# A change to a kernel

A Trainium2 kernel in raw Bass. Each change is traced through the code before it is run; then its result is given, and at the end why.

## The inputs

From the reference program:

~~~python
kernel_name = 'mk_adj_ffn_d1_adj_r2_f2d2fd'
~~~

The reference program's inputs, by name, type and shape:

~~~text
x: float32 [10000, 128]
adj: float32 [10000, 10000]
L0_gnn_item_feat: float32 [10000, 128]
L0_gnn_W_item: float32 [128, 128]
L0_gnn_b_item: float32 [128]
L0_gnn_W_user: float32 [128, 128]
L0_gnn_b_user: float32 [128]
L0_ffn_W_ih: float32 [512, 128]
L0_ffn_W_hh: float32 [512, 128]
L0_ffn_b_ih: float32 [512]
L0_ffn_b_hh: float32 [512]
L0_ffn_W_lin: float32 [2, 128]
L0_ffn_b_lin: float32 [2]
L0_ffn_fw_att: float32 [1, 128]
L0_ffn_bw_att: float32 [1, 128]
~~~

## The kernel

This version passes the check below. Parts that the changes do not touch are left out, as marked.

~~~python
from contextlib import ExitStack
import concourse.bass as bass
from concourse import mybir
P = 128
N = 10000
HID = 128
NB = 20
BW = N // NB
CH = N // P
TAIL = N - CH * P
PIECES = 20
SIZES = [CH // PIECES + (r < CH % PIECES) for r in range(PIECES)]
STARTS = [sum(SIZES[:r]) for r in range(PIECES)]
MAXC = max(SIZES)
RAW = 4
CUT = 4
HALF = 2
HALVES = 2 * PIECES
LAST = PIECES - 1
assert PIECES % RAW == 0 and HALVES % CUT == 0 and SIZES[LAST] < MAXC == 2 * HALF
SUB = 4
SW = BW // SUB
QUADS = (CH + 1 + 3) // 4
AHEAD = 3
PARTS = (0, 1, 4, 8, 12, 16, QUADS)
EPS = 1e-5
K = 250
L = N // K
W = L
STEPS = W + L
KG = K // 2
HL = L // 2
PAIRS = L // 2
SLOTS = K + 1
WHOLE = BW // L
assert BW - WHOLE * L == HL
OUTS = 25
OW = N // OUTS
HANDOVER_TOL = 2.0 ** -19
assert K * L == N and OW % L == 0 and L % 8 == 0 and OW >= 3 * L
Z_BANK = (0, 2)
T_BANK = (4, 5)
D_BANK = (6, 7)
AT = dict(relu=1, x1=2, bias=2, rows2=3, stats2=4, pair2=5, eps2=6, scale2=7, norm2=8, back2=9, out2=10,
          rows1=12, stats1=13, pair1=14, eps1=15, scale1=16, norm1=17, back1=18, out1=19,
          store=9, load=11, wx=10)
def program(nc, xT, itemT, adj_main, adj_tail, w_itemT, b_item, w_userT, b_user, w_ihT, w_hhT,
            b_ih, b_hh, w_linT, b_lin, fw, bw, out):
    f32 = mybir.dt.float32
    f32r = mybir.dt.float32r
    i32 = mybir.dt.int32
    ALU = mybir.AluOpType
    ACT = mybir.ActivationFunctionType
    ds = bass.ds
    x1_dram = nc.dram_tensor("x1_copy", (P, N), f32).ap()
    ctx = ExitStack()
    with ctx:
        def sb(name, shape, dt=f32, where=ctx):
            return where.enter_context(nc.sbuf_tensor(name, shape, dt))
        def pb(name, shape, where=ctx):
            return where.enter_context(nc.psum_tensor(name, shape, f32))
        def sem(name):
            return ctx.enter_context(nc.semaphore(name))
        u = sb("u", [P, L * SLOTS])
        centre = sb("centre", [P, P])
        ident = sb("ident", [P, P])
        ones = sb("ones", [P, P])
# ... lines 68 to 79 left out
        thr = sb("thr", [P, 1])
# ... lines 81 to 83 left out
        dfb = sb("dfb", [P, 1])
        mbw = sb("mbw", [P, 1])
        okmin = sb("okmin", [P, 1])
        flag = sb("flag", [P, 1], i32)
        total = sb("total", [P, 1])
        first = ExitStack()
# ... lines 90 to 115 left out
        x1 = sb("x1", [P, N])
        y = sb("y", [P, N])
        hist = sb("hist", [P, L, K])
        C = sb("C", [P, K])
# ... lines 120 to 125 left out
        gh = sb("gh", [P, 2, 2, K])
        mgh = sb("mgh", [P, 2, 2, K])
        run = sb("run", [P, 2, 2, K])
# ... lines 129 to 133 left out
        h_head = sb("h_head", [P, L])
        gh_head = sb("gh_head", [P, L])
        cum_head = sb("cum_head", [P, L + 1])
        y_head = sb("y_head", [P, L])
        cum = sb("cum", [P, K + 1])
        shift = sb("shift", [P, K])
        g_gt = sb("g_gt", [P, 4])
        g_fc = sb("g_fc", [P, 1])
        g_ig = sb("g_ig", [P, 1])
        g_tanh = sb("g_tanh", [P, 1])
        g_C = sb("g_C", [P, 1])
        g_H = sb("g_H", [P, 1])
        g_gh = sb("g_gh", [P, BW])
        g_cum = sb("g_cum", [P, BW + 1])
        psZ = pb("psZ", [P, 8, 512])
# ... lines 149 to 162 left out
        dfb_ready = sem("dfb_ready")
# ... lines 164 to 186 left out
        t0_ready = [sem("t0_a"), sem("t0_b")]
        t1_ready = [sem("t1_a"), sem("t1_b")]
# ... lines 189 to 197 left out
        head_steps = sem("head_steps")
        d_ready = sem("d_ready")
        gated = sem("gated")
        run_ready = sem("run_ready")
        run_reset = sem("run_reset")
        mgh_ready = sem("mgh_ready")
        run_c_ready = sem("run_c_ready")
        base_ready = sem("base_ready")
        own_ready = sem("own_ready")
        y_ready = sem("y_ready")
        check = sem("check")
        ok_sum = sem("ok_sum")
        flag_ready = sem("flag_ready")
        cum_ready = sem("cum_ready")
# ... lines 212 to 221 left out
        g_end = sem("g_end")
        g_restored = sem("g_restored")
        total_ready = sem("total_ready")
        shift_ready = sem("shift_ready")
        out_ready_v = sem("out_ready_v")
        out_ready_p = sem("out_ready_p")
        head_out = sem("head_out")
        out_done = sem("out_done")
        def cols(c0, n=1):
            return slice(c0 * BW, (c0 + n) * BW)
        def half_cols(r, h):
            n = HALF if h == 0 else SIZES[r] - HALF + (r == LAST)
            return n * BW, h * HALF * BW
        def by_pool(f):
            return f % 3 == 2
        def chunks_of(t, a, b):
            return t[:, a * L:b * L].rearrange("p (k l) -> p k l", l=L)
        def shift_of(a, b):
            return shift[:, a:b].unsqueeze(2).to_broadcast([P, b - a, L])
        def by_step(l0, l1, s0, s1):
            return u[:, :].rearrange("p (l s) -> p l s", s=SLOTS)[:, l0:l1, s0:s1]
        def zb(g, bank):
            return psZ[:, Z_BANK[g] + bank, 0:2 * KG]
        def tb(g, j, n=1):
            return psZ[:, T_BANK[g], j * KG:(j + n) * KG]
        def group(t, g):
            return t[:, g * KG:(g + 1) * KG]
        block = ctx.enter_context(nc.Block())
        @block.sync
        def _(sp):
            def load_items(i):
                c0, c1 = 4 * PARTS[i] * P, min(4 * PARTS[i + 1] * P, N)
                sp.dma_start(u[:, L + c0:L + c1], itemT[:, c0:c1]).then_inc(item_in[i], 16)
            load_items(0)
            load_items(1)
            def load_block(j, wait=True, move=True, prefetch=True, items={}):
                for r in range(PIECES):
                    if wait or r >= RAW:
                        sp.wait_ge(lo_ready, HALVES * j + 2 * (r - RAW + 1))
                    sp.dma_start(raw[:, r % RAW, 0:SIZES[r] * BW],
                                 adj_main[j, :, STARTS[r] * BW:(STARTS[r] + SIZES[r]) * BW])\
                        .then_inc(raw_in[r % RAW], 16)
                    if r == LAST:
                        sp.dma_start(raw[0:TAIL, r % RAW, SIZES[r] * BW:(SIZES[r] + 1) * BW], adj_tail[j])\
                            .then_inc(raw_in[r % RAW], 16)
                    for i in items.get(r, ()):
                        load_items(i)
                    if move and r == AT["store"]:
                        sp.wait_ge(x1_ready, j)
                        sp.dma_start(x1_dram[:, ds((j - 1) * BW, BW)], xb[:, (j + 1) % 2, :])\
                            .then_inc(x1_stored, 16)
                    if move and prefetch and r == AT["load"]:
                        sp.wait_ge(x1_stored, 16 * j)
                        sp.wait_ge(ln_rows, 2 * j + 1)
                        sp.dma_start(xb[:, (j + 1) % 2, :], xT[:, ds((j + 1) * BW, BW)]).then_inc(xb_in, 16)
            load_block(0, wait=False, move=False, items={0: (2,), 2: (3,), 3: (4, 5)})
            with nc.sync.Fori(1, NB - 1) as j:
                load_block(j)
            load_block(NB - 1, prefetch=False)
            sp.wait_ge(x1_ready, NB)
            sp.wait_ge(x1_stored, 16 * (NB - 1))
            sp.dma_start(x1_dram[:, cols(NB - 1)], xb[:, (NB - 1) % 2, :]).then_inc(x1_stored, 16)
            sp.wait_ge(x1_stored, 16 * NB)
            sp.wait_ge(u_ready, NB)
            sp.dma_start(x1[:, :], x1_dram).then_inc(x1_back, 16)
            by_v = by_p = 0
            for f in range(OUTS):
                if f == 0:
                    sp.wait_ge(head_out, 4)
                if by_pool(f):
                    by_p += 1
                    sp.wait_ge(out_ready_p, by_p)
                else:
                    by_v += 1
                    sp.wait_ge(out_ready_v, by_v)
                sp.dma_start(out[:, f * OW:(f + 1) * OW], y[:, f * OW:(f + 1) * OW]).then_inc(out_done, 16)
            sp.wait_ge(out_done, 16 * OUTS)
        @block.gpsimd
        def _(pool):
            pool.memset(ident[:, :], 0.0).then_inc(const_ready, 1)
            pool.memset(centre[:, :], -1.0 / HID).then_inc(const_ready, 1)
            pool.memset(ones[:, :], 1.0).then_inc(const_ready, 1)
            pool.memset(minus_half[:, :], -0.5).then_inc(const_ready, 1)
            pool.memset(inv_rows[:, :], 1.0 / HID).then_inc(const_ready, 1)
# ... lines 306 to 310 left out
            def inv_std(m):
                pool.wait_ge(ln_eps, m + 1)
                pool.tensor_tensor(rstd[:, :], var[:, :], minus_half[0:SW, :].to_broadcast([SW, SUB]),
                                   ALU.pow).then_inc(ln_rstd, 1)
# ... lines 315 to 336 left out
            def steps_of(t, i):
                return t[:, ds(2 * i, 2), :]
            def write_y(i, par):
                pool.wait_ge(run_c_ready, i + 1)
                pool.wait_ge(own_ready, i + 1)
                rows = y[:, :].rearrange("p (k l) -> p l k", l=L)[:, ds(2 * i, 2), :]
                pool.tensor_tensor(rows, own[:, par, :, :], run_c[:, par, :, :], ALU.add).then_inc(y_ready, 1)
            def sums(i, par, reset=False):
                pool.wait_ge(gated, i + 1)
                if reset:
                    pool.memset(run[:, par, 0, 0:3:2], 0.0).then_inc(run_reset, 1)
                    pool.wait_ge(run_reset, 1)
                pool.tensor_tensor(run[:, par, 1, :], run[:, par, 0, :], gh[:, par, 0, :], ALU.add)\
                    .then_inc(run_ready, 1)
                pool.wait_ge(run_ready, 2 * i + 2)
                if not (isinstance(i, int) and i == 0):
                    pool.wait_ge(run_c_ready, i)
                pool.tensor_tensor(run[:, 1 - par, 0, :], run[:, par, 1, :], gh[:, par, 1, :], ALU.add)\
                    .then_inc(run_ready, 1)
                if not (isinstance(i, int) and i == 0):
                    write_y(i - 1, 1 - par)
                rows = x1[:, :].rearrange("p (k l) -> p l k", l=L)[:, ds(2 * i, 2), :]
                pool.tensor_tensor(base[:, :, :], hist[:, ds(2 * i, 2), :], rows, ALU.add).then_inc(base_ready, 1)
                pool.wait_ge(base_ready, i + 1)
                pool.wait_ge(mgh_ready, i + 1)
                pool.tensor_tensor(own[:, par, :, :], base[:, :, :], mgh[:, par, :, :], ALU.add).then_inc(own_ready, 1)
                pool.wait_ge(own_ready, i + 1)
                pool.wait_ge(run_ready, 2 * i + 3)
            sums(0, 0)
            sums(1, 1)
            with nc.gpsimd.Fori(1, PAIRS // 4) as i:
                sums(2 * i, 0)
                sums(2 * i + 1, 1)
            pool.wait_ge(h_ready[0], W + HL)
            pool.tensor_copy(cap_h[:, 1:2], hist[:, HL - 1, 0:1]).then_inc(cap_h_ready, 1)
            pool.tensor_copy(cap_h[:, 0:1], hist[:, HL - 1, 2:3]).then_inc(cap_h_ready, 1)
            sums(PAIRS // 2, 0, reset=True)
            sums(PAIRS // 2 + 1, 1)
            with nc.gpsimd.Fori(PAIRS // 4 + 1, PAIRS // 2) as i:
                sums(2 * i, 0)
                sums(2 * i + 1, 1)
            write_y(PAIRS - 1, 1)
            pool.wait_ge(y_ready, PAIRS)
            pool.wait_ge(shift_ready, 1)
            for f in range(1, OUTS):
                if by_pool(f):
                    a, b = f * OW // L, (f + 1) * OW // L
                    pool.tensor_tensor(chunks_of(y, a, b), chunks_of(y, a, b), shift_of(a, b), ALU.add)\
                        .then_inc(out_ready_p, 1)
        @block.scalar
        def _(act):
            act.dma_start(wi[:, :], w_itemT).then_inc(wi_in, 16)
            act.dma_start(bi[:, :], b_item[0:1, :].to_broadcast([P, HID])).then_inc(wi_in, 16)
            act.dma_start(xb[:, 0, :], xT[:, cols(0)]).then_inc(x_in[0], 16)
            act.dma_start(wx[:, :], w_ihT).then_inc(wx_in, 16)
# ... lines 392 to 396 left out
            act.dma_start(wl[:, :], w_linT).then_inc(w_in, 16)
            act.dma_start(bl[:, :], b_lin[0:1, :].to_broadcast([P, 2])).then_inc(w_in, 16)
            act.dma_start(fwc[:, :], fw).then_inc(w_in, 16)
            act.dma_start(bwc[:, :], bw).then_inc(w_in, 16)
            act.dma_start(xb[:, 1, :], xT[:, cols(1)]).then_inc(x_in[1], 16)
            def relu(j):
                act.wait_ge(halves_done, HALVES * (j + 1))
                nc.scalar.activation(rl[:, :], psG[:, j % 2, 0:BW], ACT.Relu, bias=bu[:, 0:1])\
                    .then_inc(relu_done, 1)
            def normalise(m):
                act.wait_ge(ln_scale, m + 1)
                for s in range(SUB):
                    last = nc.scalar.activation(normed[0:SW, s * HID:(s + 1) * HID], psT[0:SW, s * HID:(s + 1) * HID],
                                                ACT.Identity, bias=shift_rows[:, s:s + 1], scale=rstd[:, s:s + 1])
                last.then_inc(ln_normed, 1)
            def out_v(m):
                act.wait_ge(ln_back, m + 1)
                nc.scalar.activation(v[:, :], psV[:, 0:BW], ACT.Copy).then_inc(v_ready, 1)
            def out_u(m, odd, pair):
                act.wait_ge(ln_back, m + 1)
                a, b = (HL, BW) if odd else (0, WHOLE * L)
                first = 1 + WHOLE + odd if odd else 1
                steps = u[:, :].rearrange("p (l s) -> p s l", s=SLOTS)
                nc.scalar.activation(steps[:, ds(first + 2 * BW // L * pair, WHOLE), :],
                                     psV[:, a:b].rearrange("p (s l) -> p s l", l=L), ACT.Copy, bias=1.0)
                half, a = (slice(HL, L), 0) if odd else (slice(0, HL), WHOLE * L)
                nc.scalar.activation(steps[:, ds(1 + WHOLE + 2 * BW // L * pair, 1), half],
                                     psV[:, a:a + HL].unsqueeze(1), ACT.Copy, bias=1.0).then_inc(u_ready, 1)
            def split_hi(j, r, h, wait=True):
                s = 2 * r + h
                n, at = half_cols(r, h)
                per_block = PIECES // RAW + (r % RAW == LAST % RAW)
                arrived = 16 * (per_block * j + r // RAW + 1 + (r == LAST))
                if h == 0:
                    act.wait_ge(raw_in[r % RAW], arrived)
                if wait or s >= CUT:
                    act.wait_ge(halves_done, HALVES * j + (s - CUT + 1))
                nc.scalar.activation(a_hi[:, s % CUT, 0:n], raw[:, r % RAW, at:at + n], ACT.Copy)\
                    .then_inc(hi_ready, 1)
# ... lines 436 to 453 left out
            def item_hi_part(q):
                act.wait_ge(item_sum, q + 1)
                n = min(4, CH + 1 - 4 * q) * HID
                src = u[:, L + 4 * q * P:L + 4 * q * P + n] if q < QUADS - 1 else sq[:, 0:n]
                nc.scalar.activation(item_hi[:, 4 * q * HID:4 * q * HID + n], src, ACT.Copy)\
                    .then_inc(item_hi_ready, 1)
# ... lines 460 to 469 left out
            def gates(n, g):
                act.wait_ge(z0_ready[g], n + 1)
                nc.scalar.activation(tb(g, 0, 2), zb(g, 0), ACT.Tanh).then_inc(t0_ready[g], 1)
                act.wait_ge(z1_ready[g], n + 1)
                nc.scalar.activation(go[:, g, :], zb(g, 1), ACT.Tanh).then_inc(t1_ready[g], 1)
            def cell_tanh(n, g):
                act.wait_ge(c_ready[g], n + 1)
                nc.scalar.activation(tb(g, 3), group(C, g), ACT.Tanh, scale=0.5).then_inc(th_ready[g], 1)
            def scale_gated(i, par):
                act.wait_ge(gated, i + 1)
                if not (isinstance(i, int) and i < 2):
                    act.wait_ge(own_ready, i - 1)
                nc.scalar.activation(mgh[:, par, :, :], gh[:, par, :, :], ACT.Copy, scale=mbw[:, 0:1])\
                    .then_inc(mgh_ready, 1)
            def scale_run(i, par):
                act.wait_ge(run_ready, 2 * i + 2)
                if not (isinstance(i, int) and i < 2):
                    act.wait_ge(y_ready, i - 1)
                nc.scalar.activation(run_c[:, par, :, :], run[:, par, :, :], ACT.Copy, scale=dfb[:, 0:1])\
                    .then_inc(run_c_ready, 1)
            def lstm(n, extra=None):
                gates(n, 0)
                gates(n, 1)
                cell_tanh(n, 0)
                if extra is not None:
                    extra()
                cell_tanh(n, 1)
            def lstm_pair(i, par):
                lstm(W + 2 * i + 3, lambda: scale_gated(i, par))
                lstm(W + 2 * i + 4, lambda: scale_run(i, par))
            act.wait_ge(u_ready, NB)
            act.wait_ge(dfb_ready, 1)
            with nc.scalar.Fori(0, W // 4) as i:
                for r in range(4):
# ... lines 504 to 507 left out
            lstm_pair(1, 1)
            with nc.scalar.Fori(1, PAIRS // 2 - 1) as i:
                lstm_pair(2 * i, 0)
                lstm_pair(2 * i + 1, 1)
            lstm(STEPS - 1, lambda: scale_gated(PAIRS - 2, 0))
            scale_run(PAIRS - 2, 0)
            scale_gated(PAIRS - 1, 1)
            scale_run(PAIRS - 1, 1)
            act.wait_ge(flag_ready, 1)
            redo = act.value_load(flag[0:1, 0:1], min_val=0, max_val=1)
            with act.If(redo > 0):
                with nc.scalar.Fori(0, N) as t:
                    act.wait_ge(g_z, t + 1)
                    nc.scalar.activation(g_gt[:, :], psZ[:, 0, 0:4], ACT.Tanh).then_inc(g_t, 1)
                    act.wait_ge(g_c, t + 1)
                    nc.scalar.activation(g_tanh[:, :], g_C[:, :], ACT.Tanh, scale=0.5).then_inc(g_th, 1)
        @block.tensor
        def _(pe):
            def to_rows(m, par):
                if not (isinstance(m, int) and m == 0):
                    pe.wait_ge(ln_normed, m)
                for s in range(SUB):
                    last = pe.transpose(psT[0:SW, s * HID:(s + 1) * HID], xb[:, par, s * SW:(s + 1) * SW], ident[:, :])
                last.then_inc(ln_rows, 1)
            def to_columns(m, reader=None, count=0):
                pe.wait_ge(ln_normed, m + 1)
                if reader is not None:
                    pe.wait_ge(reader, count)
                for s in range(SUB):
                    last = pe.transpose(psV[:, s * SW:(s + 1) * SW], normed[0:SW, s * HID:(s + 1) * HID],
                                        ident[0:SW, 0:SW])
                last.then_inc(ln_back, 1)
            def body(j, par, has2=True, has1=True, items=False):
                bank = psG[:, par, 0:BW]
                for r in range(PIECES):
# ... lines 543 to 610 left out
            def from_input(n, g, row, late=0, wait=True, alone=False):
                cols_in = u[:, ds(row * SLOTS + late + g * KG, KG)]
                for bank in range(2):
                    if wait:
                        pe.wait_ge((t0_ready, t1_ready)[bank][g], n)
                    for j in range(2):
                        q = 2 * bank + j
                        last = pe.matmul(zb(g, bank)[:, j * KG:(j + 1) * KG], wx[:, q * HID:(q + 1) * HID], cols_in,
                                         start=(j == 0), stop=alone, skip_group_check=True)
                    if alone:
                        last.then_inc((z0_ready, z1_ready)[bank][g], 1)
            def from_state(n, g, row):
                pe.wait_ge(h_ready[g], n)
                for bank in range(2):
                    for j in range(2):
                        q = 2 * bank + j
                        last = pe.matmul(zb(g, bank)[:, j * KG:(j + 1) * KG], wh[:, q * HID:(q + 1) * HID],
                                         hist[:, row, g * KG:(g + 1) * KG], start=False, stop=True,
                                         skip_group_check=True)
                    last.then_inc((z0_ready, z1_ready)[bank][g], 1)
            def logits(row, par, half):
                pe.matmul(psZ[:, D_BANK[par], half * K:(half + 1) * K], wd[:, :], hist[:, row, :],
                          start=True, stop=True).then_inc(d_ready, 1)
            def lstm(n, row, next_row, late=0):
                from_state(n, 0, row)
                from_state(n, 1, row)
                for g in range(2):
                    from_input(n + 1, g, next_row, late)
            def lstm_pair(i, par, more=True):
                for half in range(2):
                    n = W + 2 * i + half + 1
                    from_state(n, 0, 2 * i + half)
                    from_state(n, 1, 2 * i + half)
                    if half == 0 and not (isinstance(i, int) and i < 2):
                        pe.wait_ge(gated, i - 1)
                    logits(2 * i + half, par, half)
                    if more or half == 0:
                        for g in range(2):
                            from_input(n + 1, g, 2 * i + half + 2, 1)
# ... lines 650 to 667 left out
            pe.wait_ge(head_h, 1)
            pe.matmul(psZ[:, D_BANK[1], 0:L], wd[:, :], h_head[:, :], start=True, stop=True).then_inc(head_d, 1)
            lstm_pair(0, 0)
            pe.wait_ge(head_steps, 1)
            lstm_pair(1, 1)
            with nc.tensor.Fori(1, PAIRS // 4 - 1) as i:
# ... lines 674 to 678 left out
                lstm_pair(2 * i + 1, 1)
            lstm_pair(PAIRS - 2, 0)
            from_state(STEPS - 1, 0, L - 2)
            from_state(STEPS - 1, 1, L - 2)
            pe.wait_ge(gated, PAIRS - 2)
            logits(L - 2, 1, 0)
            pe.wait_ge(h_ready[0], STEPS)
            pe.wait_ge(h_ready[1], STEPS)
            logits(L - 1, 1, 1)
            pe.wait_ge(check, 5)
            pe.wait_ge(t0_ready[0], STEPS)
            pe.matmul(psZ[:, 0, 0:1], ones[:, :], okmin[:, :], start=True, stop=True).then_inc(ok_sum, 1)
            pe.wait_ge(flag_ready, 1)
            redo = pe.value_load(flag[0:1, 0:1], min_val=0, max_val=1)
            with pe.If(redo > 0):
                pe.wait_ge(g_restored, 2)
                with nc.tensor.Fori(0, K) as k:
                    with nc.tensor.Fori(0, L) as l:
                        pe.wait_ge(g_h, k * L + l + 1)
                        for q in range(4):
                            pe.matmul(psZ[:, 0, q:q + 1], wx[:, q * HID:(q + 1) * HID],
                                      u[:, ds(l * SLOTS + k + 1, 1)], start=True, stop=False)
                            last = pe.matmul(psZ[:, 0, q:q + 1], wh[:, q * HID:(q + 1) * HID], g_H[:, :],
                                             start=False, stop=True)
                        last.then_inc(g_z, 1)
                pe.wait_ge(g_hist, N)
                with nc.tensor.Fori(0, NB) as f:
# ... lines 706 to 709 left out
        def _(dve):
            def stats(m):
                dve.wait_ge(ln_rows, m + 1)
                for s in range(SUB):
                    dve.bn_stats(moments[:, s, :], psT[0:SW, s * HID:(s + 1) * HID]).then_inc(ln_moments, 1)
            def pair_up(m):
                dve.wait_ge(ln_moments, SUB * (m + 1))
                dve.tensor_tensor(mean_gap[:, :], moments[:, :, 1], moments[:, :, 4], ALU.subtract).then_inc(ln_pair, 1)
                dve.tensor_tensor(spread[:, :], moments[:, :, 2], moments[:, :, 5], ALU.add).then_inc(ln_pair, 1)
                dve.tensor_tensor(mean_sum[:, :], moments[:, :, 1], moments[:, :, 4], ALU.add).then_inc(ln_pair, 1)
            def eps(m):
                dve.wait_ge(ln_pair, 3 * (m + 1))
                dve.tensor_tensor(gap_sq[:, :], mean_gap[:, :], mean_gap[:, :], ALU.mult).then_inc(ln_terms, 1)
                dve.tensor_scalar(spread[:, :], spread[:, :], 1.0 / HID, EPS, ALU.mult, ALU.add).then_inc(ln_terms, 1)
                dve.wait_ge(ln_terms, 2 * (m + 1))
                dve.scalar_tensor_tensor(var[:, :], gap_sq[:, :], 0.25, spread[:, :], ALU.mult, ALU.add)\
                    .then_inc(ln_eps, 1)
            def row_scale(m):
                dve.wait_ge(ln_rstd, m + 1)
                dve.scalar_tensor_tensor(shift_rows[:, :], mean_sum[:, :], -0.5, rstd[:, :], ALU.mult, ALU.mult)\
                    .then_inc(ln_scale, 1)
            def add_relu(j):
                dve.wait_ge(relu_done, j + 1)
                dve.tensor_tensor(xb[:, j % 2, :], xb[:, j % 2, :], rl[:, :], ALU.add).then_inc(x1_ready, 1)
            def split_lo(j, r, h):
                s = 2 * r + h
                n, at = half_cols(r, h)
                dve.wait_ge(hi_ready, HALVES * j + s + 1)
                dve.tensor_tensor(a_lo[:, s % CUT, 0:n], raw[:, r % RAW, at:at + n],
                                  a_hi[:, s % CUT, 0:n].bitcast(f32), ALU.subtract).then_inc(lo_ready, 1)
# ... lines 740 to 757 left out
            def item_lo_part(q):
                n = min(4, CH + 1 - 4 * q)
                src = u[:, L + 4 * q * P:L + (4 * q + n) * P] if q < QUADS - 1 else sq[:, 0:n * HID]
                dve.wait_ge(item_hi_ready, q + 1)
                dve.tensor_tensor(item_lo[:, 4 * q * HID:(4 * q + n) * HID], src,
                                  item_hi[:, 4 * q * HID:(4 * q + n) * HID].bitcast(f32), ALU.subtract)\
                    .then_inc(item_ready, 1)
# ... lines 765 to 800 left out
            dve.wait_ge(wx_psum, 1)
            dve.tensor_scalar(wx[:, 0:2 * HID], psW[:, 0:2 * HID], 0.5, None, ALU.mult).then_inc(prep, 1)
            dve.tensor_scalar(wx[:, 2 * HID:3 * HID], psW[:, 2 * HID:3 * HID], 1.0, None, ALU.mult).then_inc(prep, 1)
            dve.tensor_scalar(wx[:, 3 * HID:4 * HID], psW[:, 3 * HID:4 * HID], 0.5, None, ALU.mult).then_inc(prep, 1)
            dve.wait_ge(w_in, 16 * 7)
            dve.tensor_scalar(wh[:, 0:2 * HID], wh[:, 0:2 * HID], 0.25, None, ALU.mult).then_inc(prep, 1)
            dve.tensor_scalar(wh[:, 2 * HID:3 * HID], wh[:, 2 * HID:3 * HID], 0.5, None, ALU.mult).then_inc(prep, 1)
            dve.tensor_scalar(wh[:, 3 * HID:4 * HID], wh[:, 3 * HID:4 * HID], 0.25, None, ALU.mult).then_inc(prep, 1)
            dve.tensor_tensor(wdc[:, :], wl[:, 1:2], wl[:, 0:1], ALU.subtract).then_inc(prep, 1)
            dve.tensor_tensor(thr0[:, :], bl[:, 0:1], bl[:, 1:2], ALU.subtract).then_inc(prep, 1)
            dve.tensor_scalar(hfw[:, :], fwc[:, :], 0.5, None, ALU.mult).then_inc(prep, 1)
            dve.tensor_scalar(mbw[:, :], bwc[:, :], -0.5, None, ALU.mult).then_inc(prep, 1)
            with nc.vector.Fori(1, NB - 1) as j:
                body(j)
# ... lines 815 to 818 left out
            eps(2 * NB - 1)
            row_scale(2 * NB - 1)
            dve.wait_ge(u_ready, NB)
            dve.memset(C[:, :], 0.0).then_inc(zeroed, 1)
            dve.wait_ge(prep, 12)
            dve.tensor_tensor(dfb[:, :], hfw[:, :], mbw[:, :], ALU.add).then_inc(dfb_ready, 1)
            dve.tensor_scalar(thr[:, :], thr0[:, :], 2.0, None, ALU.mult).then_inc(wd_ready, 1)
            dve.tensor_scalar(wd[:, :], ones[:, :], wdc[:, 0:1], None, ALU.mult).then_inc(wd_ready, 1)
            dve.wait_ge(zeroed, 1)
            def products(n, g):
                dve.wait_ge(t0_ready[g], n + 1)
                dve.scalar_tensor_tensor(tb(g, 2), tb(g, 1), 1.0, group(C, g), ALU.add, ALU.mult)\
                    .then_inc(parts[g], 1)
                dve.wait_ge(t1_ready[g], n + 1)
                dve.scalar_tensor_tensor(ig[:, g, :], tb(g, 0), 1.0, go[:, g, 0:KG], ALU.add, ALU.mult)\
                    .then_inc(parts[g], 1)
            def cell(n, g):
                dve.wait_ge(parts[g], 2 * n + 2)
                dve.scalar_tensor_tensor(group(C, g), tb(g, 2), 0.5, ig[:, g, :], ALU.mult, ALU.add)\
                    .then_inc(c_ready[g], 1)
            def state(n, g, row):
                dve.wait_ge(th_ready[g], n + 1)
                dve.scalar_tensor_tensor(hist[:, row, g * KG:(g + 1) * KG], go[:, g, KG:2 * KG], 1.0, tb(g, 3),
                                         ALU.add, ALU.mult).then_inc(h_ready[g], 1)
            def lstm(n, row):
                products(n, 0)
                cell(n, 0)
                products(n, 1)
                state(n, 0, row)
                cell(n, 1)
                state(n, 1, row)
            def gate(i, par):
                dve.wait_ge(d_ready, 2 * i + 2)
                if not (isinstance(i, int) and i < 2):
                    dve.wait_ge(run_ready, 2 * i - 1)
                    dve.wait_ge(mgh_ready, i - 1)
                d = psZ[:, D_BANK[par], 0:2 * K].rearrange("p (s k) -> p s k", k=K)
                dve.scalar_tensor_tensor(gh[:, par, :, :], d, thr[:, 0:1], hist[:, ds(2 * i, 2), :],
                                         ALU.is_gt, ALU.mult).then_inc(gated, 1)
            def lstm_pair(i, par):
                lstm(W + 2 * i + 2, 2 * i + 2)
                gate(i, par)
                lstm(W + 2 * i + 3, 2 * i + 3)
# ... lines 862 to 879 left out
            dve.tensor_tensor_scan(cum_head[:, 1:L + 1], gh_head[:, :], gh_head[:, :], cum_head[:, 0:1],
                                   ALU.add, ALU.bypass).then_inc(head_steps, 1)
            dve.scalar_tensor_tensor(y_head[:, :], gh_head[:, :], mbw[:, 0:1], h_head[:, :], ALU.mult, ALU.add)\
                .then_inc(head_steps, 1)
            lstm_pair(1, 1)
            dve.wait_ge(head_steps, 3)
            dve.scalar_tensor_tensor(y_head[:, :], cum_head[:, 0:L], dfb[:, 0:1], y_head[:, :], ALU.mult, ALU.add)\
                .then_inc(head_steps, 1)
            dve.tensor_copy(cum[:, 1:2], cum_head[:, L:L + 1]).then_inc(cum_ready, 1)
            dve.wait_ge(head_steps, 4)
            dve.tensor_tensor(y_head[:, :], y_head[:, :], x1_head[:, :], ALU.add).then_inc(head_steps, 1)
            with nc.vector.Fori(1, PAIRS // 4 - 1) as i:
                lstm_pair(2 * i, 0)
                lstm_pair(2 * i + 1, 1)
            lstm_pair(PAIRS // 2 - 2, 0)
            dve.wait_ge(c_ready[0], W + HL)
            dve.tensor_copy(cap_c[:, 1:2], C[:, 0:1]).then_inc(cap_ready, 1)
            dve.tensor_copy(cap_c[:, 0:1], C[:, 2:3]).then_inc(cap_ready, 1)
            lstm_pair(PAIRS // 2 - 1, 1)
            with nc.vector.Fori(PAIRS // 4, PAIRS // 2 - 1) as i:
                lstm_pair(2 * i, 0)
                lstm_pair(2 * i + 1, 1)
            dve.wait_ge(cap_h_ready, 3)
            lstm_pair(PAIRS - 2, 0)
            gate(PAIRS - 1, 1)
            dve.wait_ge(c_ready[0], STEPS)
            dve.wait_ge(c_ready[1], STEPS)
            dve.wait_ge(h_ready[0], STEPS)
            dve.wait_ge(h_ready[1], STEPS)
            dve.wait_ge(cap_ready, 3)
            dve.tensor_tensor(dif[:, 0:K - 1], hist[:, L - 1, 0:K - 1], cap_h[:, :], ALU.subtract).then_inc(check, 1)
            dve.tensor_tensor(dif[:, K - 1:], C[:, 0:K - 1], cap_c[:, :], ALU.subtract).then_inc(check, 1)
            dve.wait_ge(check, 2)
            dve.tensor_tensor(dif[:, :], dif[:, :], dif[:, :], ALU.mult).then_inc(check, 1)
            dve.wait_ge(check, 3)
            dve.tensor_scalar(dif[:, :], dif[:, :], HANDOVER_TOL ** 2, None, ALU.is_le).then_inc(check, 1)
            dve.wait_ge(check, 4)
            dve.tensor_reduce(okmin[:, :], dif[:, :], mybir.AxisListType.X, ALU.min).then_inc(check, 1)
            dve.wait_ge(run_ready, 2 * PAIRS + 1)
            dve.wait_ge(cum_ready, 1)
            dve.tensor_tensor(cum[:, 0:1], run[:, 0, 0, 1:2], cum[:, 1:2], ALU.add).then_inc(cum_ready, 1)
            dve.wait_ge(cum_ready, 2)
            dve.tensor_tensor(cum[:, 2:3], run[:, 0, 0, 0:1], cum[:, 0:1], ALU.add).then_inc(cum_ready, 1)
            dve.wait_ge(cum_ready, 3)
            dve.tensor_tensor_scan(cum[:, 3:K + 1], run[:, 0, 0, 2:K], run[:, 0, 0, 2:K], cum[:, 2:3],
                                   ALU.add, ALU.bypass).then_inc(cum_ready, 1)
            dve.wait_ge(cum_ready, 4)
            dve.wait_ge(ok_sum, 1)
            dve.tensor_scalar(flag[:, :], psZ[:, 0, 0:1], float(P) - 0.5, None, ALU.is_lt).then_inc(flag_ready, 1)
            dve.wait_ge(flag_ready, 1)
            redo = dve.value_load(flag[0:1, 0:1], min_val=0, max_val=1)
            with dve.If(redo > 0):
                dve.wait_ge(y_ready, PAIRS)
                dve.wait_ge(head_steps, 5)
                dve.tensor_copy(by_step(0, L, 1, 2), u_head[:, :]).then_inc(g_restored, 1)
                dve.tensor_copy(x1[:, 0:L], x1_head[:, :]).then_inc(g_restored, 1)
                dve.memset(g_C[:, :], 0.0).then_inc(g_restored, 1)
                dve.wait_ge(g_restored, 3)
                dve.memset(g_H[:, :], 0.0).then_inc(g_h, 1)
                with nc.vector.Fori(0, N) as t:
# ... lines 940 to 950 left out
                    dve.wait_ge(g_h, t + 2)
                    dve.tensor_copy(y[:, ds(t, 1)], g_H[:, :]).then_inc(g_hist, 1)
                dve.wait_ge(g_hist, N)
                dve.memset(g_cum[:, BW:BW + 1], 0.0).then_inc(g_out, 1)
                with nc.vector.Fori(0, NB) as f:
                    rows = y[:, ds(f * BW, BW)]
                    dve.wait_ge(g_out, 4 * f + 1)
                    dve.tensor_copy(g_cum[:, 0:1], g_cum[:, BW:BW + 1]).then_inc(g_out, 1)
                    dve.wait_ge(g_d, f + 1)
                    dve.scalar_tensor_tensor(g_gh[:, :], psZ[:, 2, 0:BW], thr[:, 0:1], rows, ALU.is_gt, ALU.mult)\
                        .then_inc(g_out, 1)
                    dve.wait_ge(g_out, 4 * f + 3)
                    dve.tensor_tensor_scan(g_cum[:, 1:BW + 1], g_gh[:, :], g_gh[:, :], g_cum[:, 0:1],
                                           ALU.add, ALU.bypass).then_inc(g_out, 1)
                    dve.scalar_tensor_tensor(rows, g_gh[:, :], mbw[:, 0:1], rows, ALU.mult, ALU.add)\
                        .then_inc(g_terms, 1)
                    dve.wait_ge(g_out, 4 * f + 4)
                    dve.wait_ge(g_terms, 2 * f + 1)
                    dve.scalar_tensor_tensor(rows, g_cum[:, 0:BW], dfb[:, 0:1], rows, ALU.mult, ALU.add)\
                        .then_inc(g_terms, 1)
                    dve.wait_ge(g_terms, 2 * f + 2)
                    dve.tensor_tensor(rows, rows, x1[:, ds(f * BW, BW)], ALU.add).then_inc(g_out, 1)
                dve.wait_ge(g_out, 4 * NB + 1)
                dve.memset(cum[:, 0:K], 0.0).then_inc(g_end, 1)
                dve.tensor_copy(cum[:, K:K + 1], g_cum[:, BW:BW + 1]).then_inc(g_end, 1)
                dve.tensor_copy(y_head[:, :], y[:, 0:L]).then_inc(g_end, 1)
                dve.wait_ge(g_end, 3)
                dve.tensor_copy(y[:, HL:L], y[:, 2 * L:2 * L + HL]).then_inc(g_end, 1)
                dve.wait_ge(g_end, 4)
            dve.scalar_tensor_tensor(total[:, :], cum[:, K:K + 1], -1.0, mbw[:, :], ALU.mult, ALU.mult)\
                .then_inc(total_ready, 1)
            dve.wait_ge(total_ready, 1)
            dve.tensor_scalar(shift[:, :], cum[:, 0:K], dfb[:, 0:1], total[:, 0:1], ALU.mult, ALU.add)\
                .then_inc(shift_ready, 1)
            dve.wait_ge(shift_ready, 1)
            dve.wait_ge(y_ready, PAIRS)
            dve.wait_ge(head_steps, 5)
            dve.tensor_scalar(y[:, 2 * L:2 * L + HL], y[:, HL:L], shift[:, 0:1], None, ALU.add).then_inc(head_out, 1)
            dve.tensor_scalar(y[:, 2 * L + HL:3 * L], y[:, 2 * L + HL:3 * L], shift[:, 2:3], None, ALU.add)\
                .then_inc(head_out, 1)
            dve.tensor_scalar(y[:, L:2 * L], y[:, L:2 * L], shift[:, 1:2], None, ALU.add).then_inc(head_out, 1)
            dve.wait_ge(head_out, 1)
            dve.tensor_scalar(y[:, 0:L], y_head[:, :], total[:, 0:1], None, ALU.add).then_inc(head_out, 1)
            for f in range(OUTS):
                if not by_pool(f):
                    a, b = max(f * OW // L, 3), (f + 1) * OW // L
                    dve.tensor_tensor(chunks_of(y, a, b), chunks_of(y, a, b), shift_of(a, b), ALU.add)\
                        .then_inc(out_ready_v, 1)
def kernel(x, adj, L0_gnn_item_feat, L0_gnn_W_item, L0_gnn_b_item, L0_gnn_W_user, L0_gnn_b_user,
           L0_ffn_W_ih, L0_ffn_W_hh, L0_ffn_b_ih, L0_ffn_b_hh, L0_ffn_W_lin, L0_ffn_b_lin,
           L0_ffn_fw_att, L0_ffn_bw_att):
    import numpy as np
    import concourse.bacc as bacc
    from concourse.bass_utils import run_bass_kernel_spmd
    adjT = np.asarray(adj).T
    main = adjT[:CH * P].reshape(CH, P, NB, BW).transpose(2, 1, 0, 3).reshape(NB, P, CH * BW)
    short = adjT[CH * P:].reshape(TAIL, NB, BW).transpose(1, 0, 2)
    host = [
        ("xT", np.asarray(x).T), ("itemT", np.asarray(L0_gnn_item_feat).T),
        ("adj_main", main), ("adj_tail", short),
        ("w_itemT", np.asarray(L0_gnn_W_item).T), ("b_item", np.asarray(L0_gnn_b_item).reshape(1, HID)),
        ("w_userT", np.asarray(L0_gnn_W_user).T), ("b_user", np.asarray(L0_gnn_b_user).reshape(HID, 1)),
        ("w_ihT", np.asarray(L0_ffn_W_ih).T), ("w_hhT", np.asarray(L0_ffn_W_hh).T),
        ("b_ih", np.asarray(L0_ffn_b_ih).reshape(1, 4 * HID)), ("b_hh", np.asarray(L0_ffn_b_hh).reshape(1, 4 * HID)),
        ("w_linT", np.asarray(L0_ffn_W_lin).T), ("b_lin", np.asarray(L0_ffn_b_lin).reshape(1, 2)),
        ("fw", np.asarray(L0_ffn_fw_att).reshape(HID, 1)), ("bw", np.asarray(L0_ffn_bw_att).reshape(HID, 1)),
    ]
    nc = bacc.Bacc("TRN2", target_bir_lowering=False, num_devices=1)
    arrays, args = {}, []
    for name, a in host:
        a = np.ascontiguousarray(a)
        arrays[f"in_{name}"] = a
        args.append(nc.dram_tensor(f"in_{name}", a.shape, mybir.dt.from_np(a.dtype), kind="ExternalInput").ap())
    out = nc.dram_tensor("out_0", (HID, N), mybir.dt.float32, kind="ExternalOutput").ap()
    program(nc, *args, out)
    r = run_bass_kernel_spmd(nc, [arrays], core_ids=[0])
    return np.ascontiguousarray(r.results[0]["out_0"].T)
~~~

## The check

Each version is built for the chip and then run in the instruction-level simulator with its race detector on. The run must end, and the outputs must be finite and agree with the reference within bounds. A version can fail by a data race, a semaphore race, a deadlock, NaN or inf, wrong values, a read of memory that it has not written, or a refusal by the build. The simulator fills memory that was never written with NaN and refuses most reads of bytes that still belong to an earlier tile. The race detector takes semaphore waits and drains, with what follows from them, as order. Queue order serves between TensorE's matmuls and transposes, except in the row-tile case below; on another engine it does not order a compute instruction's write after an earlier compute instruction's read, whatever the distance. It also counts as data races, when nothing orders them, two engines on one PSUM bank and 32-partition quadrant, reads included; two matmuls from different row tiles of one tiling mode into one bank and quadrant; and two Pool instructions in which different Q7 cores both read or both write the same 16 partitions, the cores being counted from each operand's start partition. A wait on an engine's compute instruction covers its earlier compute instructions. Most reads of SBUF or PSUM bytes last written under another tensor's name are refused, padding included.

## Change 1, to the kernel above

~~~diff
--- before.py
+++ after.py
@@ -41,6 +41,9 @@
 Z_BANK = (0, 2)
 T_BANK = (4, 5)
 D_BANK = (6, 7)
+SUM_BANK, TOT_BANK = 0, 1
+SHIFT_BANK, OK_BANK = 4, 2
+CHECK_AFTER = 15
 AT = dict(relu=1, x1=2, bias=2, rows2=3, stats2=4, pair2=5, eps2=6, scale2=7, norm2=8, back2=9, out2=10,
           rows1=12, stats1=13, pair1=14, eps1=15, scale1=16, norm1=17, back1=18, out1=19,
           store=9, load=11, wx=10)
@@ -137,6 +140,7 @@
         y_head = sb("y_head", [P, L])
         cum = sb("cum", [P, K + 1])
         shift = sb("shift", [P, K])
+        dfd = sb("dfd", [P, P])
         g_gt = sb("g_gt", [P, 4])
         g_fc = sb("g_fc", [P, 1])
         g_ig = sb("g_ig", [P, 1])
@@ -226,6 +230,13 @@
         out_ready_v = sem("out_ready_v")
         out_ready_p = sem("out_ready_p")
         head_out = sem("head_out")
+        dfd_ready = sem("dfd_ready")
+        row_sums = sem("row_sums")
+        totals = sem("totals")
+        last_rows = sem("last_rows")
+        shift_sb_ready = sem("shift_sb_ready")
+        g_final = sem("g_final")
+        g_out_done = sem("g_out_done")
         out_done = sem("out_done")
         def cols(c0, n=1):
             return slice(c0 * BW, (c0 + n) * BW)
@@ -236,8 +247,10 @@
             return f % 3 == 2
         def chunks_of(t, a, b):
             return t[:, a * L:b * L].rearrange("p (k l) -> p k l", l=L)
-        def shift_of(a, b):
-            return shift[:, a:b].unsqueeze(2).to_broadcast([P, b - a, L])
+        def last_row(l):
+            return x1[:, :].rearrange("p (k l) -> p k l", l=L)[:, :, l]
+        def shift_of(a, b, t=None):
+            return (shift if t is None else t)[:, a:b].unsqueeze(2).to_broadcast([P, b - a, L])
         def by_step(l0, l1, s0, s1):
             return u[:, :].rearrange("p (l s) -> p l s", s=SLOTS)[:, l0:l1, s0:s1]
         def zb(g, bank):
@@ -285,7 +298,7 @@
             sp.wait_ge(u_ready, NB)
             sp.dma_start(x1[:, :], x1_dram).then_inc(x1_back, 16)
             by_v = by_p = 0
-            for f in range(OUTS):
+            for f in (*range(1, OUTS), 0):
                 if f == 0:
                     sp.wait_ge(head_out, 4)
                 if by_pool(f):
@@ -372,12 +385,15 @@
             pool.tensor_copy(cap_h[:, 0:1], hist[:, HL - 1, 2:3]).then_inc(cap_h_ready, 1)
             sums(PAIRS // 2, 0, reset=True)
             sums(PAIRS // 2 + 1, 1)
-            with nc.gpsimd.Fori(PAIRS // 4 + 1, PAIRS // 2) as i:
+            with nc.gpsimd.Fori(PAIRS // 4 + 1, PAIRS // 2 - 1) as i:
                 sums(2 * i, 0)
                 sums(2 * i + 1, 1)
-            write_y(PAIRS - 1, 1)
-            pool.wait_ge(y_ready, PAIRS)
-            pool.wait_ge(shift_ready, 1)
+            sums(PAIRS - 2, 0)
+            pool.wait_ge(run_c_ready, PAIRS - 1)
+            write_y(PAIRS - 2, 0)
+            pool.wait_ge(y_ready, PAIRS - 1)
+            pool.wait_ge(last_rows, 2)
+            pool.wait_ge(shift_sb_ready, 1)
             for f in range(1, OUTS):
                 if by_pool(f):
                     a, b = f * OW // L, (f + 1) * OW // L
@@ -511,8 +527,9 @@
                 lstm_pair(2 * i + 1, 1)
             lstm(STEPS - 1, lambda: scale_gated(PAIRS - 2, 0))
             scale_run(PAIRS - 2, 0)
-            scale_gated(PAIRS - 1, 1)
-            scale_run(PAIRS - 1, 1)
+            act.wait_ge(total_ready, 1)
+            nc.scalar.activation(shift[:, :], cum[:, 0:K], ACT.Identity, scale=dfb[:, 0:1], bias=total[:, 0:1])\
+                .then_inc(shift_sb_ready, 1)
             act.wait_ge(flag_ready, 1)
             redo = act.value_load(flag[0:1, 0:1], min_val=0, max_val=1)
             with act.If(redo > 0):
@@ -521,6 +538,10 @@
                     nc.scalar.activation(g_gt[:, :], psZ[:, 0, 0:4], ACT.Tanh).then_inc(g_t, 1)
                     act.wait_ge(g_c, t + 1)
                     nc.scalar.activation(g_tanh[:, :], g_C[:, :], ACT.Tanh, scale=0.5).then_inc(g_th, 1)
+                with nc.scalar.Fori(0, OUTS) as f:
+                    act.wait_ge(g_final, f + 1)
+                    act.dma_start(out[:, ds(f * OW, OW)], y[:, ds(f * OW, OW)]).then_inc(g_out_done, 16)
+                act.wait_ge(g_out_done, 16 * OUTS)
         @block.tensor
         def _(pe):
             def to_rows(m, par):
@@ -682,12 +703,32 @@
             from_state(STEPS - 1, 1, L - 2)
             pe.wait_ge(gated, PAIRS - 2)
             logits(L - 2, 1, 0)
+            def add_up(w, columns, at, first=False, last=False):
+                return pe.matmul(psZ[:, SUM_BANK, at * K:(at + 1) * K], w[:, :], columns, start=first, stop=last,
+                                 skip_group_check=True)
+            def add_total(columns, first=False, last=False):
+                return pe.matmul(psZ[:, TOT_BANK, 0:K], ident[:, :], columns, start=first, stop=last)
+            pe.wait_ge(t1_ready[0], STEPS)
+            pe.wait_ge(t1_ready[1], STEPS)
+            pe.wait_ge(run_ready, 2 * PAIRS - 1)
+            add_up(ident, hist[:, L - 2, :], 0, first=True)
+            add_total(run[:, 1, 0, :], first=True)
             pe.wait_ge(h_ready[0], STEPS)
             pe.wait_ge(h_ready[1], STEPS)
             logits(L - 1, 1, 1)
+            pe.wait_ge(gated, PAIRS)
+            add_total(gh[:, 1, 0, :])
+            pe.wait_ge(dfd_ready, 1)
+            add_up(dfd, run[:, 1, 0, :], 0)
+            add_up(ident, last_row(L - 2), 0, last=True).then_inc(row_sums, 1)
+            pe.wait_ge(gated, PAIRS + 1)
+            add_total(gh[:, 1, 1, :], last=True).then_inc(totals, 1)
+            add_up(ident, hist[:, L - 1, :], 1)
+            add_up(dfd, run[:, 1, 0, :], 1)
+            add_up(dfd, gh[:, 1, 0, :], 1)
+            add_up(ident, last_row(L - 1), 1, last=True).then_inc(row_sums, 1)
             pe.wait_ge(check, 5)
-            pe.wait_ge(t0_ready[0], STEPS)
-            pe.matmul(psZ[:, 0, 0:1], ones[:, :], okmin[:, :], start=True, stop=True).then_inc(ok_sum, 1)
+            pe.matmul(psZ[:, OK_BANK, 0:1], ones[:, :], okmin[:, :], start=True, stop=True).then_inc(ok_sum, 1)
             pe.wait_ge(flag_ready, 1)
             redo = pe.value_load(flag[0:1, 0:1], min_val=0, max_val=1)
             with pe.If(redo > 0):
@@ -822,6 +863,8 @@
             dve.memset(C[:, :], 0.0).then_inc(zeroed, 1)
             dve.wait_ge(prep, 12)
             dve.tensor_tensor(dfb[:, :], hfw[:, :], mbw[:, :], ALU.add).then_inc(dfb_ready, 1)
+            dve.wait_ge(dfb_ready, 1)
+            dve.tensor_scalar(dfd[:, :], ident[:, :], dfb[:, 0:1], None, ALU.mult).then_inc(dfd_ready, 1)
             dve.tensor_scalar(thr[:, :], thr0[:, :], 2.0, None, ALU.mult).then_inc(wd_ready, 1)
             dve.tensor_scalar(wd[:, :], ones[:, :], wdc[:, 0:1], None, ALU.mult).then_inc(wd_ready, 1)
             dve.wait_ge(zeroed, 1)
@@ -901,7 +944,48 @@
                 lstm_pair(2 * i + 1, 1)
             dve.wait_ge(cap_h_ready, 3)
             lstm_pair(PAIRS - 2, 0)
-            gate(PAIRS - 1, 1)
+            def gate_row(half):
+                dve.scalar_tensor_tensor(gh[:, 1, half, :], psZ[:, D_BANK[1], half * K:(half + 1) * K], thr[:, 0:1],
+                                         hist[:, L - 2 + half, :], ALU.is_gt, ALU.mult).then_inc(gated, 1)
+            def last_y(half):
+                dve.wait_ge(row_sums, half + 1)
+                dve.scalar_tensor_tensor(last_row(L - 2 + half), gh[:, 1, half, :], mbw[:, 0:1],
+                                         psZ[:, SUM_BANK, half * K:(half + 1) * K], ALU.mult, ALU.add)\
+                    .then_inc(last_rows, 1)
+            dve.wait_ge(d_ready, L - 1)
+            dve.wait_ge(run_ready, 2 * PAIRS - 3)
+            dve.wait_ge(mgh_ready, PAIRS - 2)
+            gate_row(0)
+            dve.wait_ge(d_ready, L)
+            gate_row(1)
+            last_y(0)
+            tot = psZ[:, TOT_BANK, :]
+            dve.wait_ge(totals, 1)
+            dve.wait_ge(cum_ready, 1)
+            dve.tensor_tensor(cum[:, 0:1], tot[:, 1:2], cum[:, 1:2], ALU.add).then_inc(cum_ready, 1)
+            dve.wait_ge(cum_ready, 2)
+            dve.tensor_tensor(cum[:, 2:3], tot[:, 0:1], cum[:, 0:1], ALU.add).then_inc(cum_ready, 1)
+            dve.wait_ge(cum_ready, 3)
+            dve.tensor_tensor_scan(cum[:, 3:K + 1], tot[:, 2:K], hist[:, 0, 2:K], cum[:, 2:3], ALU.add, ALU.bypass)\
+                .then_inc(cum_ready, 1)
+            last_y(1)
+            dve.wait_ge(cum_ready, 4)
+            dve.scalar_tensor_tensor(total[:, :], cum[:, K:K + 1], -1.0, mbw[:, :], ALU.mult, ALU.mult)\
+                .then_inc(total_ready, 1)
+            dve.wait_ge(total_ready, 1)
+            shift_ps = psZ[:, SHIFT_BANK, 0:K]
+            dve.tensor_scalar(shift_ps, cum[:, 0:K], dfb[:, 0:1], total[:, 0:1], ALU.mult, ALU.add)\
+                .then_inc(shift_ready, 1)
+            dve.wait_ge(shift_ready, 1)
+            dve.wait_ge(y_ready, PAIRS - 1)
+            dve.wait_ge(last_rows, 2)
+            def add_shift(f):
+                a, b = max(f * OW // L, 3), (f + 1) * OW // L
+                dve.tensor_tensor(chunks_of(y, a, b), chunks_of(y, a, b), shift_of(a, b, shift_ps), ALU.add)\
+                    .then_inc(out_ready_v, 1)
+            for f in range(1, CHECK_AFTER):
+                if not by_pool(f):
+                    add_shift(f)
             dve.wait_ge(c_ready[0], STEPS)
             dve.wait_ge(c_ready[1], STEPS)
             dve.wait_ge(h_ready[0], STEPS)
@@ -915,22 +999,23 @@
             dve.tensor_scalar(dif[:, :], dif[:, :], HANDOVER_TOL ** 2, None, ALU.is_le).then_inc(check, 1)
             dve.wait_ge(check, 4)
             dve.tensor_reduce(okmin[:, :], dif[:, :], mybir.AxisListType.X, ALU.min).then_inc(check, 1)
-            dve.wait_ge(run_ready, 2 * PAIRS + 1)
-            dve.wait_ge(cum_ready, 1)
-            dve.tensor_tensor(cum[:, 0:1], run[:, 0, 0, 1:2], cum[:, 1:2], ALU.add).then_inc(cum_ready, 1)
-            dve.wait_ge(cum_ready, 2)
-            dve.tensor_tensor(cum[:, 2:3], run[:, 0, 0, 0:1], cum[:, 0:1], ALU.add).then_inc(cum_ready, 1)
-            dve.wait_ge(cum_ready, 3)
-            dve.tensor_tensor_scan(cum[:, 3:K + 1], run[:, 0, 0, 2:K], run[:, 0, 0, 2:K], cum[:, 2:3],
-                                   ALU.add, ALU.bypass).then_inc(cum_ready, 1)
-            dve.wait_ge(cum_ready, 4)
+            for f in range(CHECK_AFTER, OUTS):
+                if not by_pool(f):
+                    add_shift(f)
+            dve.wait_ge(head_steps, 5)
+            dve.tensor_scalar(y[:, 2 * L:2 * L + HL], y[:, HL:L], shift_ps[:, 0:1], None, ALU.add).then_inc(head_out, 1)
+            dve.tensor_scalar(y[:, 2 * L + HL:3 * L], y[:, 2 * L + HL:3 * L], shift_ps[:, 2:3], None, ALU.add)\
+                .then_inc(head_out, 1)
+            dve.tensor_scalar(y[:, L:2 * L], y[:, L:2 * L], shift_ps[:, 1:2], None, ALU.add).then_inc(head_out, 1)
+            dve.wait_ge(head_out, 1)
+            dve.tensor_scalar(y[:, 0:L], y_head[:, :], total[:, 0:1], None, ALU.add).then_inc(head_out, 1)
+            add_shift(0)
             dve.wait_ge(ok_sum, 1)
-            dve.tensor_scalar(flag[:, :], psZ[:, 0, 0:1], float(P) - 0.5, None, ALU.is_lt).then_inc(flag_ready, 1)
+            dve.tensor_scalar(flag[:, :], psZ[:, OK_BANK, 0:1], float(P) - 0.5, None, ALU.is_lt).then_inc(flag_ready, 1)
             dve.wait_ge(flag_ready, 1)
             redo = dve.value_load(flag[0:1, 0:1], min_val=0, max_val=1)
             with dve.If(redo > 0):
-                dve.wait_ge(y_ready, PAIRS)
-                dve.wait_ge(head_steps, 5)
+                dve.wait_ge(out_done, 16 * OUTS)
                 dve.tensor_copy(by_step(0, L, 1, 2), u_head[:, :]).then_inc(g_restored, 1)
                 dve.tensor_copy(x1[:, 0:L], x1_head[:, :]).then_inc(g_restored, 1)
                 dve.memset(g_C[:, :], 0.0).then_inc(g_restored, 1)
@@ -971,31 +1056,12 @@
                     dve.wait_ge(g_terms, 2 * f + 2)
                     dve.tensor_tensor(rows, rows, x1[:, ds(f * BW, BW)], ALU.add).then_inc(g_out, 1)
                 dve.wait_ge(g_out, 4 * NB + 1)
-                dve.memset(cum[:, 0:K], 0.0).then_inc(g_end, 1)
-                dve.tensor_copy(cum[:, K:K + 1], g_cum[:, BW:BW + 1]).then_inc(g_end, 1)
-                dve.tensor_copy(y_head[:, :], y[:, 0:L]).then_inc(g_end, 1)
-                dve.wait_ge(g_end, 3)
-                dve.tensor_copy(y[:, HL:L], y[:, 2 * L:2 * L + HL]).then_inc(g_end, 1)
-                dve.wait_ge(g_end, 4)
-            dve.scalar_tensor_tensor(total[:, :], cum[:, K:K + 1], -1.0, mbw[:, :], ALU.mult, ALU.mult)\
-                .then_inc(total_ready, 1)
-            dve.wait_ge(total_ready, 1)
-            dve.tensor_scalar(shift[:, :], cum[:, 0:K], dfb[:, 0:1], total[:, 0:1], ALU.mult, ALU.add)\
-                .then_inc(shift_ready, 1)
-            dve.wait_ge(shift_ready, 1)
-            dve.wait_ge(y_ready, PAIRS)
-            dve.wait_ge(head_steps, 5)
-            dve.tensor_scalar(y[:, 2 * L:2 * L + HL], y[:, HL:L], shift[:, 0:1], None, ALU.add).then_inc(head_out, 1)
-            dve.tensor_scalar(y[:, 2 * L + HL:3 * L], y[:, 2 * L + HL:3 * L], shift[:, 2:3], None, ALU.add)\
-                .then_inc(head_out, 1)
-            dve.tensor_scalar(y[:, L:2 * L], y[:, L:2 * L], shift[:, 1:2], None, ALU.add).then_inc(head_out, 1)
-            dve.wait_ge(head_out, 1)
-            dve.tensor_scalar(y[:, 0:L], y_head[:, :], total[:, 0:1], None, ALU.add).then_inc(head_out, 1)
-            for f in range(OUTS):
-                if not by_pool(f):
-                    a, b = max(f * OW // L, 3), (f + 1) * OW // L
-                    dve.tensor_tensor(chunks_of(y, a, b), chunks_of(y, a, b), shift_of(a, b), ALU.add)\
-                        .then_inc(out_ready_v, 1)
+                dve.scalar_tensor_tensor(total[:, :], g_cum[:, BW:BW + 1], -1.0, mbw[:, :], ALU.mult, ALU.mult)\
+                    .then_inc(g_end, 1)
+                dve.wait_ge(g_end, 1)
+                with nc.vector.Fori(0, OUTS) as f:
+                    rows = y[:, ds(f * OW, OW)]
+                    dve.tensor_scalar(rows, rows, total[:, 0:1], None, ALU.add).then_inc(g_final, 1)
 def kernel(x, adj, L0_gnn_item_feat, L0_gnn_W_item, L0_gnn_b_item, L0_gnn_W_user, L0_gnn_b_user,
            L0_ffn_W_ih, L0_ffn_W_hh, L0_ffn_b_ih, L0_ffn_b_hh, L0_ffn_W_lin, L0_ffn_b_lin,
            L0_ffn_fw_att, L0_ffn_bw_att):
~~~

### Trace

1. The hunks, in order.
- Constants: `SUM_BANK, TOT_BANK = 0, 1`, `SHIFT_BANK, OK_BANK = 4, 2`, `CHECK_AFTER = 15`. These banks are shared with `Z_BANK` and `T_BANK`.
- Buffer `dfd` [P, P], 512 bytes per partition. Seven semaphores.
- `last_row(l)`, a view of `x1`; `shift_of` takes a tensor.
- SP stores pieces 1 to 24, then 0.
- Pool ends with `sums(PAIRS - 2, 0)` and `write_y(PAIRS - 2, 0)`, then waits `last_rows` and `shift_sb_ready`.
- ACT drops the last `scale_gated`/`scale_run`, writes `shift`, and issues the fallback stores.
- PE adds sums in banks 0 and 1, and moves the check to bank 2.
- DVE adds `dfd`, `gate_row`, `last_y`, the totals from PSUM, the PSUM shift in bank 4, `add_shift`; the old tail is removed and the fallback finishes `y` itself.

2. Constants: N = 10000, K = 250, L = 40, PAIRS = 20, STEPS = 80, OUTS = 25, OW = 400. SBUF grows by 512 bytes per partition; the total cannot be formed from the printed lines, so it is skipped.

3. `dfd`: DVE waits `dfb_ready`, then reads `ident` and `dfb`. `ident` has been used since the layer norm. PE waits `dfd_ready` 1. Closed by `pe.wait_ge(dfd_ready, 1)`.

4. Do the PE sums meet a live gate bank? Bank 0 is `zb(0, 0)`, bank 1 is `zb(0, 1)`, bank 2 is `zb(1, 0)`. The last ACT readers are those of n = 79. PE waits `t1_ready[0]` and `t1_ready[1]` at 80, and in `gates` the t0 activation precedes the t1 one, so a wait on the later one covers it. Closed.

5. `add_up(ident, hist[:, L - 2, :], 0, first=True)` sets start for the bank; the later half `at=1` begins without start. By the Trainium skill on PSUM, start clears the bits of the whole bank and quadrants, so the first write to columns 250 to 499 overwrites. The values of both halves are right. Bank 1 has one group with one start.

6. `run`: pair 18 (par 0) writes `run[:, 1, 0, :]` as its second add, raising `run_ready` to 1 + 2*19 = 39 if the head contributes one, as the waits `2 * i + 3` imply. PE waits `2 * PAIRS - 1` = 39. Agreed.

7. Gate counts. `gate(0)` to `gate(18)` leave `gated` = 19. `gate_row(0)` makes it 20, `gate_row(1)` 21. PE waits `PAIRS` = 20 and `PAIRS + 1` = 21. `d_ready`: one per `logits`, so row 38 makes it 39 and row 39 makes it 40. DVE waits `L - 1` = 39 and then `L` = 40. The counts agree.

8. Who else is on bank 7 while `gate_row(0)` reads it? `D_BANK[1]` = 7. `gate_row(0)` reads `psZ[:, 7, 0:250]` after `d_ready` 39 and the waits on `run_ready` and `mgh_ready`. PE writes `logits(L - 1, 1, 1)` into `psZ[:, 7, 250:500]`. Its last waits are `h_ready[0]` and `h_ready[1]` at 80. Those increments come from `state(79, ...)` in `lstm_pair(PAIRS - 2, 0)`, which stand ahead of `gate_row(0)` on DVE. The PE wait for `gated` 20 stands after that matmul, not before it. In the other direction, `gate_row(0)` waits for 39, which row 38 alone meets; it does not wait for 40. Neither side is ordered after the other.

9. Is this harmless because the columns differ? The Trainium skill on PSUM says a different address in the same bank and quadrant still collides, TensorE write against VectorE read included, and the guard must be by bank and quadrant. Both accesses cover all 128 partitions. The old `gate(PAIRS - 1, 1)` waited for both logits through `2 * i + 2` = 40, so it read after the second write; splitting it into rows removed that order. Timing also favours overlap: `h_ready` 80 releases the matmul just as DVE moves on to `gate_row(0)`. This is a bank conflict, unordered on every schedule.

10. The same question for bank 0. PE signals `row_sums` 1, then waits `gated` 21, writes bank 1, then `add_up(ident, hist[:, L - 1, :], 1)` into bank 0. DVE increments `gated` to 21 in `gate_row(1)` and only then runs `last_y(0)`, reading bank 0 columns 0 to 249. PE waits on no `last_rows`. That is a second unordered pair on one bank.

11. Bank 1: DVE reads `tot` after `totals` 1, and PE writes no more there. `tot` and `hist` give the scan one PSUM input. Bank 4: the shift write follows `state(79, 0)`, whose completion reached PE by `h_ready` and came back by `row_sums` and `totals`. ACT's `tb(0, 3)` write was waited for by `th_ready[0]`. Closed.

12. Where do rows 38 and 39 of `y` come from? Pool's last `write_y(PAIRS - 2, 0)` covers rows 36 and 37. `last_y` writes `last_row(...)`, which is a view of `x1`, not `y`. `add_shift` then reads `chunks_of(y, a, b)`, all 40 rows of each chunk. No printed line of the normal path writes `y` rows 38 and 39 beforehand. Those bytes are unwritten under the name `y`, so this read would be refused. It comes after `shift_ready`, later than steps 8 and 10. Some declarations are left out, but `y` is printed as its own tensor.

13. ACT's `shift` write after `total_ready` 1 reads `cum`, finished by `cum_ready` 4 before `total`. Pool waits `shift_sb_ready`. The fallback waits `out_done` 400, and its stores are issued from ACT after `g_final`; nothing there comes earlier.

14. Ranking. Met first is the bank 7 pair: `logits(L - 1, 1, 1)` against `gate_row(0)`, with no wait in either direction. Bank 0 follows, then the unwritten rows of `y`. The forecast is a data race through a PSUM bank conflict; a refused read of `y` is the nearest alternative, should the detector report only later.

Verdict before the run: it fails with a data race (chance of passing: 3 in 100).

### Result

The version failed with a data race.

~~~text
PsumBankConflict: PSUM bank conflict (core 0): PE WRITE(psZ) and the earlier DVE READ(psZ) both use PSUM bank 7, partitions 0-31, and nothing orders them: the earlier instruction is DVE instruction #1987 and engine PE is only synchronized with DVE instructions through #1986.
Prior Instruction I-5820 : DVE TensorScalarPtr wait:S[mgh_ready]>=18 out=[dt.float32@gh_set+500:[[1000, 128], [1, 250]]] in=[dt.float32@psZ_set+3584:[[4096, 128], [1, 250]], dt.float32@thr_set:[[1, 128], [1, 1]], dt.float32@hist_set+9500:[[10000, 128], [1, 250]]] op0=AluOpType.is_gt reverse0=False op1=AluOpType.mult reverse1=False apply_transpose=False is_tensor_scalar_addr=False is_scalar_tensor_tensor=True is_tensor_tensor_scan=False negate_second_output=False  update:S[gated]++1
Current Instruction I-4409 :  PE Matmult wait:S[h_b]>=80 out=[dt.float32@psZ_set+3834:[[4096, 128], [1, 250]]] in=[dt.float32@hist_set+9750:[[10000, 128], [1, 250]], dt.float32@wd_set:[[128, 128], [1, 128]]] start_tensor_calc=True stop_tensor_calc=True tile_size=(128, 128) tile_position=(0, 0)  update:S[d_ready]++1
~~~

## Trying a fix

Step 8 found it: the PE write is `logits(L - 1, 1, 1)`, released by `h_b` 80, and the bank 7 reader is `gate_row(0)`, DVE instruction #1987. PE is ordered only through #1986. Steps 10 and 12 name two further slips, mended here too.

~~~diff
--- before.py
+++ after.py
@@ -248,6 +248,6 @@
         def chunks_of(t, a, b):
             return t[:, a * L:b * L].rearrange("p (k l) -> p k l", l=L)
-        def last_row(l):
-            return x1[:, :].rearrange("p (k l) -> p k l", l=L)[:, :, l]
+        def last_row(l, t=x1):
+            return t[:, :].rearrange("p (k l) -> p k l", l=L)[:, :, l]
         def shift_of(a, b, t=None):
             return (shift if t is None else t)[:, a:b].unsqueeze(2).to_broadcast([P, b - a, L])
@@ -716,6 +716,6 @@
             pe.wait_ge(h_ready[0], STEPS)
             pe.wait_ge(h_ready[1], STEPS)
+            pe.wait_ge(gated, PAIRS)
             logits(L - 1, 1, 1)
-            pe.wait_ge(gated, PAIRS)
             add_total(gh[:, 1, 0, :])
             pe.wait_ge(dfd_ready, 1)
@@ -724,4 +724,5 @@
             pe.wait_ge(gated, PAIRS + 1)
             add_total(gh[:, 1, 1, :], last=True).then_inc(totals, 1)
+            pe.wait_ge(last_rows, 1)
             add_up(ident, hist[:, L - 1, :], 1)
             add_up(dfd, run[:, 1, 0, :], 1)
@@ -950,5 +951,5 @@
             def last_y(half):
                 dve.wait_ge(row_sums, half + 1)
-                dve.scalar_tensor_tensor(last_row(L - 2 + half), gh[:, 1, half, :], mbw[:, 0:1],
+                dve.scalar_tensor_tensor(last_row(L - 2 + half, y), gh[:, 1, half, :], mbw[:, 0:1],
                                          psZ[:, SUM_BANK, half * K:(half + 1) * K], ALU.mult, ALU.add)\
                     .then_inc(last_rows, 1)
~~~

`gated` 20 needs only `d_ready` 39, so waiting for it before the last logits orders bank 7 without a cycle. `last_rows` 1 needs only `row_sums` 1, raised earlier, and orders bank 0. Rows 38 and 39 now land in `y`, and `x1` stays intact for the fallback. The counts close; left-out lines and an ordering conflict not yet reached remain the risk. Chance of passing: 84 in 100.

The patched version passed the check.

The pass bears out that the four edits together leave no fault that the check reports; the patched version was not run on a chip. No run tested the `last_rows` wait or the `y` output alone, so no run shows that either is needed; the case for them is read from the code. The two phrases "needs only" above are too short: `gate_row(0)` also waits for `run_ready` 37 and `mgh_ready` 18, and `last_y(0)` stands behind `gate_row(1)` on DVE, which waits for `d_ready` 40. None of these depends on an instruction behind the PE wait in question, so there is still no cycle. The patch cures the conflict. It gives up the overlap of the last logits with `gate_row(0)`, and of the row 39 sums with `last_y(0)`. Bank 7 could instead be mended by having `gate_row(0)` wait for `d_ready` 40, with PE's wait for `gated` 20 left after the logits; the two together would deadlock. That form was not run.

## Why change 1 failed

The rule is the Trainium skill's PSUM page: accesses by two engines must be guarded by bank and quadrant, not by address. Before the change, `gate(PAIRS - 1, 1)` waited for `d_ready` 2 * 19 + 2 = 40, so DVE read the bank only after both logits had been written.

A chip would be harmed when the two overlap: that page measured TensorE writes against VectorE reads raising `PSUM_COLLISION` with wrong data, disjoint columns included. This kernel's overlap on a chip was not run.

The trace in hindsight. Steps 8 and 9 decided it and hold. Recounted: `run_ready` 39, `gated` 19, 20 and 21, `d_ready` 39 and 40, `out_done` 400 all stand.

The failing run settles only step 8's pair. Step 10's bank 0 pair and step 12's unwritten `y` rows were not reached by it; the code supports both. The patched version has neither: PE waits for `last_rows` 1 before the row 39 sums enter bank 0, and `last_y` writes `last_row(L - 2 + half, y)`. Its pass does not show what either would have done if left in place.

Step 3 on `ident`, step 6 on the head's one `run_ready` count and step 7 on the calls that bring `gated` to 19 and `d_ready` to 39 lean partly on left-out lines. Step 2 left the space total open; the build accepted it.

To carry over. When one read of a PSUM bank is split so that its first half starts before the bank's last matmul, check that a wait orders that matmul against the early read wherever the two share a 32-partition quadrant, even where their columns differ.
